# A change to a kernel

A Trainium2 kernel in raw Bass. Each change is traced through the code before it is run; then its result is given, and at the end why.

## The inputs

The reference program's inputs, by name, type and shape:

~~~text
x: float32 [16, 1024, 512]
ctx_1024: float32 [16, 64, 512]
fside_Bx16_0: float32 [16, 16]
L0_xattn_ln1_w: float32 [512]
L0_xattn_ln1_b: float32 [512]
L0_xattn_ln2_w: float32 [512]
L0_xattn_ln2_b: float32 [512]
L0_xattn_Wq: float32 [512, 1024]
L0_xattn_Wkv: float32 [512, 2048]
L0_xattn_Wout: float32 [1024, 512]
L0_ffn_weight: float32 [512, 512]
L0_ffn_aux_weight1: float32 [512, 512]
L0_ffn_aux_weight2: float32 [512, 512]
L0_ffn_bias: float32 [512]
~~~

## The kernel

This version passes the check below. Parts that the changes do not touch are left out, as marked.

~~~python
from contextlib import ExitStack
import numpy as np
import concourse.bass as bass
from concourse import mybir
F32 = mybir.dt.float32
F32R = mybir.dt.float32r
ALU = mybir.AluOpType
ACT = mybir.ActivationFunctionType
AX_XY = mybir.AxisListType.XY
P = 128
BANK = 512
EPS = 1e-5
B, ROWS, D = 16, 1024, 512
CTX, H, DH = 64, 16, 64
INNER = H * DH
PAIRS = H // 2
DC = D // P
TPB = ROWS // P
T = B * TPB
RING = 8
SCALE = DH ** -0.5
assert DH == CTX == P // 2 and D == BANK and INNER == 2 * BANK and TPB == 8 == RING
# ... lines 23 to 28 stand in the diff
    xT_t = x_turned
    out_t = out.rearrange("b (n p) d -> (b n) p d", p=P)
    with ExitStack() as ctx:
        def sb(name, cols, dt=F32):
            return ctx.enter_context(nc.sbuf_tensor(name, [P, cols], dt))
        def sem(name):
            return ctx.enter_context(nc.semaphore(name))
        M_hi, M_lo = sb("M_hi", DC * INNER, F32R), sb("M_lo", DC * INNER, F32R)
        N_hi, N_lo = sb("N_hi", PAIRS * D, F32R), sb("N_lo", PAIRS * D, F32R)
# ... lines 38 to 55 stand in the diff
        var1, var2 = sb("var1", 1), sb("var2", 1)
        rs1, rs2 = sb("rs1", 1), sb("rs2", 1)
# ... lines 58 to 69 stand in the diff
        stage = [take(2 * D) for _ in range(3)]
        ctx_in = [take(D) for _ in range(3)]
# ... lines 72 to 92 stand in the diff
        def passes(eng, ps, pairs, wait_lo=None, last=True):
            n = 0
            for sh, _, mh, ml in pairs:
                for mv in (mh, ml):
                    mm = eng.matmul(ps, sh, mv, start=(n == 0), stop=False)
                    n += 1
            if wait_lo:
                wait_lo()
            for k, (_, sl, mh, _) in enumerate(pairs):
                mm = eng.matmul(ps, sl, mh, start=False, stop=(k == len(pairs) - 1))
            return mm
        RING_W = 5
        stage = stage + [stage_more[:, i * 2 * D:(i + 1) * 2 * D] for i in range(2)]
        wk_v = wkv.rearrange("(k p) (s n) -> s k p n", p=P, s=2)
        pairs_of = lambda w: w.rearrange("(g k p) n -> g p k n", p=P, k=2)
        A1, A2, W = pairs_of(aux1T), pairs_of(aux2), pairs_of(ffn_wT)
        WQ, WO = pairs_of(wqT), pairs_of(wout)
        chunks = []
# ... lines 111 to 119 stand in the diff
        CHUNKS = len(chunks)
        turn_bank, prod_ps = banks[0:4], banks[4:8]
        CTX_TILES = B * CTX // P
        pe_steps = [("mix", 0), ("mix", 1), ("turn", 0), ("w3", 0), ("w3", 1), ("turn", 1),
                    ("w3", 2), ("turn", 2), ("w3", 3), ("turn", 3)]
        steps = [("split", 0), ("split", 1), ("stats", 0), ("norm", 0), ("split", 2), ("split", 3),
                 ("center", 4), ("center", 5), ("split", 4), ("a12", 0), ("a12", 1), ("split", 5),
                 ("a12", 2), ("a12", 3), ("turn", 0), ("load", 3), ("stats", 1), ("norm", 1), ("split", 6),
# ... lines 128 to 145 stand in the diff
        CENTERED = {c: n for n, c in enumerate((4, 5, *range(WQ_FIRST, WQ_FIRST + 4)))}
        s_wbn, s_wag, s_wc = sem("s_wbn"), sem("s_wag"), sem("s_wc")
        s_bq, s_fold, s_fac = sem("s_bq"), sem("s_fold"), sem("s_fac")
        s_shi, s_slo = sem("s_shi"), sem("s_slo")
        s_cbn, s_cag, s_cv, s_crs, s_cz, s_czw, s_czb = (sem(n) for n in (
# ... lines 151 to 156 stand in the diff
                cut = lambda y: y.rearrange("p (k r) -> p k r", k=DC)
                return [cut(y[:, :])[:, :, i * P:(i + 1) * P] for y in (N_hi, N_lo)] + [cut(turn_bank[i % 4][:])]
            hi, lo, col = (Wq_hi, Wq_lo, 2048) if step == "a12" else (W3_hi, W3_lo, 0)
            return [y[:, col + i * D:col + (i + 1) * D] for y in (hi, lo)] + [prod_ps[i][:]]
        sems_of = {"a12": s_a12, "w3": s_w3, "turn": s_turn}
        ctx_t = ctx_rows.rearrange("(n p) d -> n p d", p=P)
        def setup_sp(sp):
# ... lines 164 to 168 left out
                sp.dma_start(dst, src).then_inc(s_stage[c % RING_W], 16)
            def load_row(row, dst, s):
# ... lines 171 to 176 stand in the diff
            load_chunk(2)
            load_row(ln1_w, ln1_w_row, s_ln1)
# ... lines 179 to 183 left out
            for step, i in steps:
# ... lines 185 to 191 left out
                if step == "w3" and i == 0:
# ... lines 193 to 195 left out
                    sp.dma_start(fs, fs_cols).then_inc(s_rows, 16)
                if step == "kv":
                    which, half, p = kv_where(i)
# ... lines 199 to 219 stand in the diff
            pool.memset(eps2[:], EPS).then_inc(s_const, 1)
            pool.wait_ge(s_const, 3)
            for step, i in steps:
# ... lines 223 to 226 left out
                if step == "norm":
# ... lines 228 to 231 left out
                    pool.tensor_tensor(z, z, ln1_w_row, ALU.mult).then_inc(s_czw, 1)
                    pool.wait_ge(s_czw, i + 1)
                    pool.tensor_tensor(z, z, ln1_b_row, ALU.add).then_inc(s_czb, 1)
                if step == "center":
                    n = CENTERED[i]
                    pool.wait_ge(s_wag, 2 * n + 2)
# ... lines 238 to 250 stand in the diff
                    if i in CENTERED:
                        act.wait_ge(s_wc, CENTERED[i] + 1)
                    else:
                        act.wait_ge(s_stage[i % RING_W], 16 * (i // RING_W + 1))
# ... lines 255 to 283 stand in the diff
                    dve.wait_ge(s_ctx[i % 3], 16 * (i // 3 + 1))
                    dve.bn_stats(bn1, ctx_in[i % 3]).then_inc(s_cbn, 1)
# ... lines 286 to 288 left out
                    dve.tensor_scalar(var1[:], mv1[:, 1:2], EPS, None, ALU.add).then_inc(s_cv, 1)
# ... lines 290 to 293 left out
                if step == "split":
                    _, hi, lo, col, _ = chunks[i]
# ... lines 296 to 319 left out
                if step == "center":
                    dve.wait_ge(s_stage[i % RING_W], 16 * (i // RING_W + 1))
                    if i >= WQ_FIRST:
                        dve.wait_ge(s_fold, i - WQ_FIRST + 1)
                    at_least(dve, s_wc, CENTERED[i] - 1)
                    for k in range(2):
                        n = 2 * CENTERED[i] + k
                        at_least(dve, s_wag, n)
                        dve.bn_stats(bn_w, stage[i % RING_W][:, k * D:(k + 1) * D]).then_inc(s_wbn, 1)
# ... lines 329 to 344 stand in the diff
                    ks = (2 * i, 2 * i + 1)
                    st = lambda y, k: y[:, k * D + m * P:k * D + (m + 1) * P]
                    mo = lambda y, k: y[:, k * D:(k + 1) * D]
# ... lines 348 to 351 left out
                    pe.wait_ge(s_slo, 2 * i + 2)
                    for m in range(4):
                        for k in ks:
                            pe.matmul(prod_ps[m][:], st(M_hi, k), mo(Wq_lo, k), start=False, stop=False)
                            mm = pe.matmul(prod_ps[m][:], st(M_lo, k), mo(Wq_hi, k), start=False, stop=(k == 3))
                        if i == 1:
                            mm.then_inc(s_a12[0], 1)
                if step == "w3":
# ... lines 360 to 363 left out
                    mo = lambda y, k: y[:, 2048 + k * D:2048 + (k + 1) * D]
                    passes(pe, prod_ps[i][:], [(st(M_hi, k), st(M_lo, k), mo(Wq_hi, k), mo(Wq_lo, k))
                                               for k in range(DC)]).then_inc(s_w3[0], 1)
                if step == "turn":
# ... lines 368 to 371 left out
                    for k in range(DC):
                        tr = pe.transpose(turn_bank[i % 4][:, k * P:(k + 1) * P], ctx_in[i % 3][:, k * P:(k + 1) * P], ident)
                    tr.then_inc(s_turn[0], 1)
# ... lines 375 to 394 stand in the diff
        s_kin, s_vin = sem("s_kin"), sem("s_vin")
# ... lines 396 to 402 stand in the diff
        s_sum, s_inv, s_p = two("s_sum"), two("s_inv"), two("s_p")
        s_pw, s_pr = two("s_pw"), two("s_pr")
        s_pt, s_pTh, s_pTl = two("s_pt"), two("s_pTh"), two("s_pTl")
# ... lines 406 to 434 stand in the diff
            src = kv_scratch[which].rearrange("q p b j -> b p q j")[bass.ds(b, 1)].rearrange("o p q j -> (o p) q j")
            sp.dma_start(kvf.rearrange("p (q j) -> p q j", j=CTX), src).then_inc(s, 16)
        def load_k(sp, b):
            at_least(sp, s_vp, b)
            load_kv(sp, 0, b, s_kin)
# ... lines 440 to 473 stand in the diff
        def m_ps(c, s):
            return fold_ps[c % 4][:].rearrange("p (i s a j) -> p i s a j", i=2, s=2, j=J2)[:, :, s]
        def m_part(y, c, dt=F32R):
            dc, g = m_where(c)
            cols = half_of(y[:, dc * INNER:(dc + 1) * INNER].bitcast(dt), g // 2)
            return cols.rearrange("p (a k j) -> p k a j", a=4, j=J2)[:, 2 * (g % 2):2 * (g % 2) + 2]
        def m_bank_read(pe, b8, c):
            if c % 2:
                pe.wait_ge(s_mlv, b8 + c // 2 + 1)
# ... lines 483 to 485 left out
        def fold_m_pe(pe, b8, cs, free=lambda c: None):
            for c in cs:
                if c == 0:
                    pe.wait_ge(s_kp, b8 // 8 + 1)
                if c < 4:
                    free(c)
                else:
                    m_bank_read(pe, b8, c - 4)
                dc, g = m_where(c)
                for i in range(2):
# ... lines 496 to 509 stand in the diff
                if c % 2 == 0:
                    k = c // 2
                    if k >= 2:
                        act.wait_ge(s_mlg, b8 + k - 1)
                    act.copy(in_pairs(m_cross[k % 2]), m_ps(c, 1)).then_inc(s_mq, 1)
                act.copy(m_part(M_hi, c), m_ps(c, 0)).then_inc(s_mh, 1)
        def m_dve(dve, b8, cs):
# ... lines 517 to 524 stand in the diff
                dve.tensor_tensor(rest, m_ps(c, 0), m_part(M_hi, c, F32), ALU.subtract).then_inc(s_mr, 1)
                if c % 2:
                    dve.wait_ge(s_mr, 2 * b8 + c + 1)
                    dve.tensor_tensor(m_part(M_lo, c), m_ps(c, 1), rest, ALU.add).then_inc(s_mlv, 1)
        def m_pool(pool, b8, ks):
            for k in ks:
                pool.wait_ge(s_mr, 2 * b8 + 2 * k + 1)
                pool.wait_ge(s_mq, b8 + k + 1)
                pool.tensor_tensor(m_part(M_lo, 2 * k), in_pairs(m_rest_g[k % 2]), in_pairs(m_cross[k % 2]),
                                   ALU.add).then_inc(s_mlg, 1)
        def fold_n_pe(pe, b8, ps, free):
            pe.wait_ge(s_vp, b8 // 8 + 1)
            for p in ps:
                if p < 4:
                    free(p)
# ... lines 540 to 546 stand in the diff
                act.copy(dst(c), fold_ps[c % 4][:]).then_inc(done, 1)
        def fold_lo(dve, b8, cs, produced, done, hi, lo):
# ... lines 549 to 562 stand in the diff
            act.activation(junk_ps[:], src, ACT.Identity, accum_out=st[:, 0:1]).then_inc(s_sum, 1)
            act.wait_ge(s_sum, u + 1)
            act.activation(st[:, 1:2], st[:, 0:1], ACT.Identity, scale=-1.0 / D).then_inc(s_mean, 1)
            act.wait_ge(s_mean, u + 1)
            act.activation(junk_ps[:], src, ACT.Square, bias=st[:, 1:2], accum_out=st[:, 2:3]).then_inc(s_sq, 1)
            act.wait_ge(s_sq, u + 1)
            at_least(act, s_rs, u)
            act.activation(var[:], st[:, 2:3], ACT.Identity, bias=eps[:], scale=mul / D).then_inc(s_var, 1)
# ... lines 571 to 573 left out
        def pow1(pool, u):
# ... lines 575 to 588 stand in the diff
                        attn=not known or 1 <= t <= T, x2=not known or 2 <= t <= T + 1, ffn=not known or t >= 3,
                        fold_m=m == 7 and (not known or t + 1 < T), fold_n=m == 0 and (not known or t < T),
                        more=not known or t + TPB < T)
        def ended(t, m):
            return not isinstance(t, int) or t >= 3
        def slot_sp(sp, t, m):
            has = parts(t, m)
            fetch = not isinstance(t, int) or t + 2 < T
# ... lines 597 to 604 stand in the diff
                load_v(sp, (t + 3) // 8)
            if has["x2"]:
                sp.wait_ge(s_x2w, 16 * (t - 1))
                for a in range(4):
                    src = x2_scratch[m % 2].rearrange("(g r) (a c) -> a r g c", g=4, a=4)[a]
                    dst = x2_moved[a * J2:(a + 1) * J2, :].rearrange("p (g c) -> p g c", g=4)
                    sp.dma_start(dst, src).then_inc(s_x2r, 16)
            if has["scores"]:
# ... lines 613 to 618 stand in the diff
                    for a in range(4):
# ... lines 620 to 622 left out
            if has["ffn"]:
                sp.wait_ge(s_y, t - 2)
                r = (m - 3) % RING
                sp.dma_start(out_t[bass.ds(t - 3, 1), :, :].rearrange("o p d -> (o p) d"), xr[r]).then_inc(s_xout[r], 16)
            if fetch:
                load_x(sp, t + 2, (m + 2) % RING)
        def slot_pe(pe, t, m):
            has = parts(t, m)
            first = isinstance(t, int) and t == 0
            if has["scores"]:
                pe.wait_ge(s_xTh, t + 1)
                for q in range(2):
# ... lines 635 to 642 left out
                    st = lambda y, k: y[:, k * P:(k + 1) * P]
                    passes(pe, S_ps[q][:], [(st(xT_hi, k), st(xT_lo, k), mo(M_hi, k), mo(M_lo, k)) for k in range(DC)],
                           (lambda: pe.wait_ge(s_xTl, t + 1)) if q == 0 else None).then_inc(s_sc[q], 1)
            def chain():
                pe.wait_ge(s_x2Th, t - 2)
                at_least(pe, s_fb, t - 3)
                st = lambda y, k: y[:, k * P:(k + 1) * P]
                mo = lambda y, k: y[:, k * D:(k + 1) * D]
                def before_lo():
                    if has["fold_m"]:
                        fold_m_pe(pe, t + 1, (0, 1), lambda c: pe.wait_ge(s_sb[c], t + 1))
# ... lines 654 to 662 stand in the diff
                at_least(pe, s_x2, t - 1)
                if m == 1:
                    pe.wait_ge(s_nl, t + 7)
            if first:
                fold_n_pe(pe, t, range(4), lambda c: pe.wait_ge(s_sb[c], t + 1) if c < 2 else None)
            folds = ((2, 3, 4), (5, 6, 7), (8, 9, 10, 11), (12, 13, 14, 15))
            for q in range(2):
# ... lines 670 to 677 stand in the diff
                        for mv in (N_hi, N_lo):
                            pe.matmul(O_ps[:], pT_hi[:, k * P:(k + 1) * P], n_cols(mv, k),
# ... lines 680 to 682 left out
                if has["attn"]:
                    pe.wait_ge(s_pTl[q], t)
                    for k in ks:
                        mm = pe.matmul(O_ps[:], pT_lo[:, k * P:(k + 1) * P], n_cols(N_hi, k), start=False, stop=(k == 7))
# ... lines 687 to 690 left out
        def slot_act(act, t, m):
# ... lines 692 to 701 left out
            if has["ffn"]:
                act.wait_ge(s_x2t, t - 2)
                at_least(act, s_f, t - 3)
                act.copy(x2T_hi[:], turned[:]).then_inc(s_x2Th, 1)
            if has["x2"]:
                act.wait_ge(s_x2, t - 1)
                layernorm_stats(act, xr[(m - 2) % RING], st2, var2, eps2, s_xsum2, s_mean2, s_sq2, s_var2, s_rs2, t - 2, 1.0)
            if has["scores"]:
                exp(0)
# ... lines 711 to 732 stand in the diff
                act.wait_ge(s_fb, t - 2)
                act.activation(hid, hid, ACT.Tanh).then_inc(s_th, 1)
# ... lines 735 to 738 left out
        def slot_dve(dve, t, m):
            has = parts(t, m)
            first = isinstance(t, int) and t == 0
            r2 = (m - 2) % RING
# ... lines 743 to 749 stand in the diff
                                         in1=half_of(bias, q), op0=ALU.mult, op1=ALU.add).then_inc(s_sb[q], 1)
            def maximum(q):
                dve.wait_ge(s_sb[q], t + 1)
                dve.tensor_reduce(row_max[m % 2][:, q * H2:(q + 1) * H2], heads(half_of(S[m % 2], q)), AX_XY,
                                  ALU.max).then_inc(s_mx[q], 1)
            def inverse_sums(q):
                hs = slice(q * H2, (q + 1) * H2)
                dve.wait_ge(s_ex[q], t + 1)
                dve.tensor_reduce(row_sum[m % 2][:, hs], heads(half_of(S[m % 2], q)), AX_XY, ALU.add).then_inc(s_sum[q], 1)
# ... lines 759 to 816 left out
            if ended(t, m):
# ... lines 818 to 820 left out
                dve.scalar_tensor_tensor(out=hid, in0=F_ps[:], scalar=rs2[:, 0:1], in1=ffn_bias_row[:],
# ... lines 822 to 831 stand in the diff
                fold_lo(dve, t, range(8), *N_fold)
        def slot_pool(pool, t, m):
            has = parts(t, m)
            def subtract_maximum(q):
                pool.wait_ge(s_mx[q], t + 1)
                for h in range(2):
                    s = half_of(S[m % 2], q)[:, h * 256:(h + 1) * 256].rearrange("p (s k j) -> p s k j", s=2, j=J2)
                    row = row_max[m % 2][:, q * H2 + 4 * h:q * H2 + 4 * h + 4].unsqueeze(1).unsqueeze(3)
                    last = pool.tensor_tensor(s, s, row.to_broadcast([P, 2, 4, J2]), ALU.subtract)
                last.then_inc(s_sub[q], 1)
            def normalise(q):
# ... lines 843 to 845 left out
                pool.tensor_tensor(s, s, inv, ALU.mult).then_inc(s_p[q], 1)
# ... lines 847 to 853 left out
                normalise(1)
# ... lines 855 to 861 stand in the diff
                at_least(pool, s_fb, t - 2)
# ... lines 863 to 865 left out
            if ended(t, m):
                pool.wait_ge(s_th, t - 2)
# ... lines 868 to 877 stand in the diff
            with eng.Fori(0, B - 1) as b:
# ... lines 879 to 882 left out
        with nc.Block() as block:
            @block.sync
            def _(sp):
# ... lines 886 to 889 left out
            @block.tensor
# ... lines 891 to 915 stand in the diff
                setup_pool(pool)
# ... lines 917 to 948 left out
~~~

## The check

Each version is built for the chip and then run in the instruction-level simulator with its race detector on. The run must end, and the outputs must be finite and agree with the reference within bounds. A version can fail by a data race, a semaphore race, a deadlock, NaN or inf, wrong values, a read of memory that it has not written, or a refusal by the build. The simulator fills memory that was never written with NaN and refuses most reads of bytes that still belong to an earlier tile.

## Change 1, to the kernel above

~~~diff
--- before.py
+++ after.py
@@ -23,6 +23,7 @@
 def build(nc, x, x_turned, ctx_rows, fs_cols, ln1_w, ln1_b, ln2_w, ln2_b, wqT, wkv, wout, ffn_wT, aux1T, aux2,
           ffn_bias, ident_in, out):
     p_scratch = nc.dram_tensor("p_scratch", (2, P, INNER), F32, kind="Internal").ap()
+    bias_scratch = nc.dram_tensor("bias_scratch", (B, INNER), F32, kind="Internal").ap()
     x2_scratch = nc.dram_tensor("x2_scratch", (2, P, D), F32, kind="Internal").ap()
     kv_scratch = nc.dram_tensor("kv_scratch", (2, PAIRS, P, B, CTX), F32, kind="Internal").ap()
     x_t = x.rearrange("b (n p) d -> (b n) p d", p=P)
@@ -38,18 +39,14 @@
         Wq_hi, Wq_lo = sb("Wq_hi", PAIRS * D, F32R), sb("Wq_lo", PAIRS * D, F32R)
         Wo_hi, Wo_lo = sb("Wo_hi", PAIRS * D, F32R), sb("Wo_lo", PAIRS * D, F32R)
         W3_hi, W3_lo = sb("W3_hi", DC * D, F32R), sb("W3_lo", DC * D, F32R)
-        bd = sb("bd", PAIRS * 2 * P, F32R)
-        ku_hi, ku_lo = sb("ku_hi", PAIRS * CTX, F32R), sb("ku_lo", PAIRS * CTX, F32R)
+        bdk, bdv = sb("bdk", PAIRS * 2 * P, F32R), sb("bdv", PAIRS * 2 * P, F32R)
         xT_hi, xT_lo = sb("xT_hi", D, F32R), sb("xT_lo", D, F32R)
         x2T_hi, x2T_lo = sb("x2T_hi", D, F32R), sb("x2T_lo", D, F32R)
         with nc.sbuf_tensor("stage_more", [P, 4 * D], F32) as stage_more:
             pass
         pT_hi, pT_lo = sb("pT_hi", INNER, F32R), sb("pT_lo", INNER, F32R)
         p_moved, x2_moved, turned = sb("p_moved", INNER), sb("x2_moved", D), sb("turned", D)
-        half_ones = [sb(f"half_ones{i}", P, F32R) for i in range(2)]
         ffn_bias_row = sb("ffn_bias_row", D)
-        F_fac = sb("F_fac", B * PAIRS)
-        U_fac = sb("U_fac", B * PAIRS)
         minus_half = sb("minus_half", 1)
         st1, st2 = sb("st1", 3), sb("st2", 3)
         eps1, eps2 = sb("eps1", 1), sb("eps2", 1)
@@ -58,12 +55,12 @@
         row_max = [sb(f"row_max{i}", H) for i in range(2)]
         row_sum = [sb(f"row_sum{i}", H) for i in range(2)]
         row_inv = [sb(f"row_inv{i}", 2 * H) for i in range(2)]
-        area = sb("area", 19 * D)
+        area = sb("area", 18 * D)
         def carve():
             at = [0]
             def take(cols):
                 at[0] += cols
-                assert at[0] <= 19 * D
+                assert at[0] <= 18 * D
                 return area[:, at[0] - cols:at[0]]
             return take
         take = carve()
@@ -72,21 +69,24 @@
         kv_out = [take(D) for _ in range(2)]
         ln1_w_row, ln1_b_row, ln2_w_row, ln2_b_row = (take(D) for _ in range(4))
         ident, fs, bq, bn1, bn_w, mv1, mv_w = (take(n) for n in (P, B * PAIRS, PAIRS, 6, 6, 2, 8))
+        F_fac, U_fac = take(B * PAIRS), take(B * PAIRS)
+        ku, bias_out = ctx_in[0:2], ln2_b_row
+        head_ones = bdv[:, 0:P]
+        ku_hi, ku_lo = (x2T_hi, x2T_lo), (xT_hi, xT_lo)
         take = carve()
         xr = [take(D) for _ in range(4)]
         S = [take(INNER) for _ in range(2)]
-        xT = [take(D) for _ in range(2)]
-        hid = take(D)
+        xT, hid = take(D), take(D)
         bias = take(INNER)
-        kvf, kus = take(PAIRS * CTX), take(PAIRS * CTX)
+        kvf, m_rest = take(PAIRS * CTX), take(PAIRS * CTX)
         xr = xr + [take(D) for _ in range(RING - 4)]
         m_rest_v, m_cross, m_rest_g = ([y[:, i * 2 * P:(i + 1) * 2 * P] for i in range(2)]
-                                       for y in (kus, S[0][:, 0:BANK], S[0][:, BANK:INNER]))
+                                       for y in (m_rest, S[0][:, 0:BANK], S[0][:, BANK:INNER]))
         banks = [ctx.enter_context(nc.psum_tensor(f"bank{i}", [P, BANK], F32)) for i in range(8)]
         S_ps = banks[0:2]
-        spare_ps, junk_ps, O_ps, F_ps = banks[4:8]
+        junk_ps, O_ps, F_ps = banks[5:8]
         fold_ps = banks[0:4]
-        bias_ps = (O_ps, spare_ps)
+        kb_ps = banks[0:2]
         def at_least(eng, s, n):
             if not isinstance(n, int) or n > 0:
                 eng.wait_ge(s, n)
@@ -111,9 +111,9 @@
         for g in range(2):
             chunks += [(A1[g], M_hi, M_lo, g * 1024, None), (A2[g], Wq_hi, Wq_lo, g * 1024, None)]
         chunks += [(W[g], M_hi, M_lo, 2048 + g * 1024, None) for g in range(2)]
-        chunks += [(wk_v[0, k], Wo_hi, Wo_lo, k * 1024, None) for k in range(4)]
-        WV_FIRST = len(chunks)
-        chunks += [(wk_v[1, k], M_hi, M_lo, k * 1024, "w3") for k in range(4)]
+        chunks += [(wk_v[1, k], Wo_hi, Wo_lo, k * 1024, None) for k in range(4)]
+        WK_FIRST = len(chunks)
+        chunks += [(wk_v[0, k], M_hi, M_lo, k * 1024, "w3") for k in range(4)]
         WQ_FIRST = len(chunks)
         chunks += [(WQ[g], Wq_hi, Wq_lo, g * 1024, "w3") for g in range(4)]
         chunks += [(WO[g], Wo_hi, Wo_lo, g * 1024, "k") for g in range(4)]
@@ -128,18 +128,21 @@
                  ("stats", 2), ("norm", 2), ("w3", 0), ("split", 7), ("w3", 1), ("turn", 1), ("load", 4),
                  ("stats", 3), ("norm", 3), ("split", 8), ("w3", 2), ("turn", 2), ("load", 5), ("split", 9),
                  ("w3", 3), ("turn", 3), ("load", 6), ("stats", 4), ("norm", 4)]
-        beside = {0: [("split", 10), ("stats", 5), ("norm", 5)], 1: [("split", 11)],
-                  2: [("turn", 4), ("load", 7), ("stats", 6), ("norm", 6)], 3: [("split", 12)],
-                  4: [("turn", 5), ("stats", 7), ("norm", 7)], 5: [("split", 13)], 6: [("turn", 6)], 8: [("turn", 7)],
-                  18: [("factors", 0)], 21: [("k0", 0)], 29: [("x0", 0)]}
+        beside = {0: [("split", 10), ("stats", 5), ("norm", 5)], 1: [("split", 11), ("load", 7), ("stats", 6), ("norm", 6)],
+                  2: [("turn", 4), ("stats", 7), ("norm", 7)], 3: [("split", 12)], 4: [("turn", 5)],
+                  5: [("turn", 6), ("split", 13)], 6: [("turn", 7)],
+                  24: [("k0_load", 0)], 28: [("k0", 0)], 29: [("x0", 0)]}
         for g in range(4):
             beside[(9, 10, 12, 14)[g]] = [("fold", g), ("center", WQ_FIRST + g)]
             beside[11 + 2 * g] = [("split", WQ_FIRST + g)]
-            beside[25 + g] = [("split", WQ_FIRST + 4 + g)]
+            beside[(20, 22, 25, 27)[g]] = [("split", WQ_FIRST + 4 + g)]
+        beside[15] += [("factors", 0)]
         for n in range(4 * PAIRS):
-            pe_steps += [("kv", n)] + ([("turn", 4 + n // 2)] if n in (1, 3, 5, 7) else [])
+            pe_steps += [("kv", n)] + ([("turn", {1: 4, 3: 5, 4: 6, 6: 7}[n])] if n in (1, 3, 4, 6) else [])
+            pe_steps += [("kb", n - 18)] if n >= 18 else []
             steps += [("kv", n)] + beside.get(n, [])
-        kv_where = lambda n: ((n // 8) % 2, n // 16, n % 8)
+        pe_steps += [("kb", 14), ("kb", 15)]
+        kv_where = lambda n: (1 - n // 16, (n // 8) % 2, n % 8)
         s_const, s_ones, s_ident, s_ln1, s_rows = (sem(n) for n in ("s_const", "s_ones", "s_ident", "s_ln1", "s_rows"))
         s_stage = [sem(f"s_stage{i}") for i in range(RING_W)]
         s_ctx = [sem(f"s_ctx{i}") for i in range(3)]
@@ -151,6 +154,7 @@
             "s_cbn", "s_cag", "s_cv", "s_crs", "s_cz", "s_czw", "s_czb"))
         s_a12, s_w3, s_turn = ([sem(f"{n}{w}") for w in ("", "_hi", "_lo")] for n in ("s_a12", "s_w3", "s_turn"))
         s_kv, s_kvo = sem("s_kv"), sem("s_kvo")
+        s_ku, s_kuh, s_kul, s_kb, s_kbo, s_kbst = (sem(n) for n in ("s_ku", "s_kuh", "s_kul", "s_kb", "s_kbo", "s_kbst"))
         s_kvst = [sem(f"s_kvst{i}") for i in range(2)]
         def evacuated(step, i):
             if step == "turn":
@@ -171,6 +175,13 @@
                 sp.dma_start(dst, row.rearrange("(a n) -> a n", a=1).to_broadcast([P, D])).then_inc(s, 16)
             def load_ctx(i):
                 sp.dma_start(ctx_in[i % 3], ctx_t[i]).then_inc(s_ctx[i % 3], 16)
+            def store_bias(k):
+                half, p = k // 8, k % 8
+                sp.wait_ge(s_kbo, k + 1)
+                for h in range(2):
+                    rows = bias_scratch[half * 8:half * 8 + 8].rearrange(
+                        "b (q h s k j) -> q k h b s j", q=2, h=2, s=2, k=4)[p // 4, p % 4, h:h + 1]
+                    sp.dma_start(rows, bias_out[h * DH:h * DH + 1, :].rearrange("o (b s j) -> o b s j", b=8, s=2)).then_inc(s_kbst, 16)
             load_chunk(0)
             load_chunk(1)
             load_ctx(0)
@@ -199,21 +210,24 @@
                     sp.wait_ge(s_kvo, i + 1)
                     sp.dma_start(kv_scratch[which, p, :, half * 8:half * 8 + 8, :],
                                  kv_out[i % 2].rearrange("p (b j) -> p b j", b=8)).then_inc(s_kvst[i % 2], 16)
-                if step == "k0":
+                if step == "kv" and i >= 18:
+                    store_bias(i - 18)
+                if step == "k0_load":
                     for q in s_kvst:
-                        sp.wait_ge(q, 16 * 4)
-                    sp.wait_ge(s_fold, 4)
+                        sp.wait_ge(q, 16 * 12)
                     load_k(sp, 0)
                 if step == "x0":
                     sp.wait_ge(s_slo, CHUNKS)
                     load_x(sp, 0, 0)
                     load_x(sp, 1, 1)
-                    sp.wait_ge(s_bq, 2 * 4)
-                    load_xT(sp, 0, 0)
+            load_v(sp, 0)
+            sp.wait_ge(s_kb, 2 * PAIRS)
+            load_xT(sp, 0)
+            store_bias(14)
+            store_bias(15)
             for q in s_kvst:
                 sp.wait_ge(q, 16 * 16)
-            load_xT(sp, 1, 1)
-            load_v(sp, 0)
+            load_bias(sp, 0)
         def setup_pool(pool):
             pool.memset(minus_half[:], -0.5).then_inc(s_const, 1)
             pool.memset(eps1[:], EPS * EPS).then_inc(s_const, 1)
@@ -238,13 +252,16 @@
                     rows = stage[i % RING_W].rearrange("p (k d) -> p k d", k=2)
                     means = mv_w.rearrange("p (i k s) -> p i k s", i=2, k=2)[:, n % 2, :, 0:1].to_broadcast([P, 2, D])
                     pool.tensor_tensor(rows, rows, means, ALU.subtract).then_inc(s_wc, 1)
-                if step == "k0":
-                    pool.wait_ge(s_fac, 3)
-                    k_prepare_pool(pool, 0)
-                    ku_split_lo(pool, 0)
-                if step == "x0":
-                    pow1(pool, 0)
+                if step == "kv" and i >= 16:
+                    k = i - 16
+                    pool.wait_ge(s_kuh, k + 1)
+                    pool.tensor_tensor(ku_lo[k % 2][:], ku[k % 2], ku_hi[k % 2][:].bitcast(F32), ALU.subtract).then_inc(s_kul, 1)
+            pow1(pool, 0)
         def setup_act(act):
+            def bias_evacuate(k):
+                act.wait_ge(s_kb, k + 1)
+                at_least(act, s_kbst, 32 * k)
+                act.copy(bias_out, kb_ps[k % 2][:]).then_inc(s_kbo, 1)
             for step, i in steps:
                 if step == "split":
                     _, hi, _, col, gate = chunks[i]
@@ -255,29 +272,38 @@
                     if gate == "w3":
                         act.wait_ge(s_w3[0], 4)
                     if gate == "k":
-                        act.wait_ge(s_kv, 24)
+                        act.wait_ge(s_kv, 16)
                     act.copy(hi[:, col:col + 1024], stage[i % RING_W]).then_inc(s_shi, 1)
                 if step in sems_of:
                     made, to_hi, _ = sems_of[step]
                     hi, _, ps = evacuated(step, i)
                     act.wait_ge(made, i + 1)
                     act.copy(hi, ps).then_inc(to_hi, 1)
-                if step == "kv":
+                if step == "kv" and i < 16:
                     act.wait_ge(s_kv, i + 1)
                     at_least(act, s_kvst[i % 2], 16 * (i // 2))
                     act.copy(kv_out[i % 2], prod_ps[i % 4][:]).then_inc(s_kvo, 1)
+                if step == "kv" and i >= 16:
+                    k = i - 16
+                    act.wait_ge(s_ku, k + 1)
+                    at_least(act, s_kb, k - 1)
+                    act.copy(ku_hi[k % 2][:], ku[k % 2]).then_inc(s_kuh, 1)
+                    if k >= 2:
+                        bias_evacuate(k - 2)
                 if step == "k0":
                     k_prepare_act(act, 0)
                 if step == "x0":
                     act.wait_ge(s_const, 3)
                     ln1_stats(act, 0, 0)
+            bias_evacuate(14)
+            bias_evacuate(15)
         def setup_dve(dve):
+            for y in (bdk, bdv):
+                dve.memset(y[:].bitcast(F32), 0.0).then_inc(s_ones, 1)
+            dve.wait_ge(s_ones, 2)
             for half in range(2):
-                dve.memset(half_ones[half][:].bitcast(F32), 0.0).then_inc(s_ones, 1)
-            dve.memset(bd[:].bitcast(F32), 0.0).then_inc(s_ones, 1)
-            dve.wait_ge(s_ones, 3)
-            for half in range(2):
-                dve.memset(half_ones[half][half * DH:(half + 1) * DH, :].bitcast(F32), 1.0).then_inc(s_ones, 1)
+                own = slice(half * DH, (half + 1) * DH)
+                dve.memset(bdv[own, own].bitcast(F32), 1.0).then_inc(s_ones, 1)
             for step, i in steps:
                 if step == "stats":
                     at_least(dve, s_cz, i)
@@ -329,16 +355,32 @@
                         dve.wait_ge(s_wbn, n + 1)
                         dve.bn_aggr(mv_w[:, 2 * (n % 4):2 * (n % 4) + 2], bn_w).then_inc(s_wag, 1)
                 if step == "factors":
-                    dve.tensor_scalar(F_fac[:], fs, SCALE, SCALE, ALU.mult, ALU.add).then_inc(s_fac, 1)
+                    dve.tensor_scalar(F_fac, fs, SCALE, SCALE, ALU.mult, ALU.add).then_inc(s_fac, 1)
                     dve.wait_ge(s_fac, 1)
-                    v = lambda a: a[:].rearrange("p (b q) -> p b q", q=PAIRS)
+                    v = lambda a: a.rearrange("p (b q) -> p b q", q=PAIRS)
                     dve.tensor_tensor(v(U_fac), v(F_fac), bq.unsqueeze(1).to_broadcast([P, B, PAIRS]),
                                       ALU.mult).then_inc(s_fac, 1)
                     dve.wait_ge(s_fac, 2)
-                    dve.scalar_tensor_tensor(out=U_fac[:], in0=fs, scalar=SCALE, in1=U_fac[:],
+                    dve.scalar_tensor_tensor(out=U_fac, in0=fs, scalar=SCALE, in1=U_fac,
                                              op0=ALU.mult, op1=ALU.add).then_inc(s_fac, 1)
+                if step == "kv" and i >= 16:
+                    k = i - 16
+                    half, p = k // 8, k % 8
+                    if k == 0:
+                        dve.wait_ge(s_fac, 3)
+                        dve.wait_ge(s_turn[0], CTX_TILES)
+                    by_batch = lambda a: a.rearrange("p (b j) -> p b j", b=8)
+                    of_head = lambda a: a.rearrange("p (b q) -> p q b", q=PAIRS)[:, p, half * 8:half * 8 + 8].unsqueeze(
+                        2).to_broadcast([P, 8, CTX])
+                    dve.wait_ge(s_kv, i + 1)
+                    dve.wait_ge(s_kvo, i)
+                    at_least(dve, s_kul, k - 1)
+                    dve.tensor_tensor(by_batch(ku[k % 2]), by_batch(prod_ps[i % 4][:]), of_head(U_fac), ALU.mult).then_inc(s_ku, 1)
+                    dve.wait_ge(s_kvst[i % 2], 16 * (i // 2))
+                    dve.tensor_tensor(by_batch(kv_out[i % 2]), by_batch(prod_ps[i % 4][:]), of_head(F_fac),
+                                      ALU.mult).then_inc(s_kvo, 1)
                 if step == "k0":
-                    diag_lo(dve, s_kh, s_kp, 0)
+                    diag_lo(dve, bdk, s_kh, s_kp, 0)
         def setup_pe(pe):
             for step, i in pe_steps:
                 if step == "mix":
@@ -375,20 +417,26 @@
                 if step == "kv":
                     which, half, p = kv_where(i)
                     if i == 0:
-                        pe.wait_ge(s_slo, WV_FIRST)
-                    if i == 8:
+                        pe.wait_ge(s_slo, WK_FIRST)
+                    if i == 16:
                         pe.wait_ge(s_slo, WQ_FIRST)
-                    if i in (0, 16):
+                    if i in (0, 8):
                         pe.wait_ge(s_turn[2], 4 + 4 * half)
                     if i < 4:
                         pe.wait_ge(s_w3[2], i + 1)
                     else:
                         pe.wait_ge(s_kvo, i - 3)
-                    w = (M_hi, M_lo) if which else (Wo_hi, Wo_lo)
+                    w = (Wo_hi, Wo_lo) if which else (M_hi, M_lo)
                     st = lambda y, k: y[:, k * INNER + p * P:k * INNER + (p + 1) * P]
                     mo = lambda y, k: y[:, k * 1024 + half * BANK:k * 1024 + (half + 1) * BANK]
                     passes(pe, prod_ps[i % 4][:], [(st(w[0], k), st(w[1], k), mo(N_hi, k), mo(N_lo, k))
                                                    for k in range(DC)]).then_inc(s_kv, 1)
+                if step == "kb":
+                    pe.wait_ge(s_ones, 4)
+                    pe.wait_ge(s_kul, i + 1)
+                    at_least(pe, s_kbo, i - 1)
+                    pe.matmul(kb_ps[i % 2][:], head_ones, ku_hi[i % 2][:], start=True, stop=False)
+                    pe.matmul(kb_ps[i % 2][:], head_ones, ku_lo[i % 2][:], start=False, stop=True).then_inc(s_kb, 1)
         two = lambda name: [sem(f"{name}{i}") for i in range(2)]
         s_xin = [sem(f"s_xin{i}") for i in range(RING)]
         s_xout = [sem(f"s_xout{i}") for i in range(RING)]
@@ -396,7 +444,7 @@
         s_xsum1, s_mean1, s_sq1, s_var1, s_rs1 = (sem(n) for n in ("s_xsum1", "s_mean1", "s_sq1", "s_var1", "s_rs1"))
         s_xsum2, s_mean2, s_sq2, s_var2, s_rs2 = (sem(n) for n in ("s_xsum2", "s_mean2", "s_sq2", "s_var2", "s_rs2"))
         s_x2w, s_x2r, s_x2t = sem("s_x2w"), sem("s_x2r"), sem("s_x2t")
-        s_xT = two("s_xT")
+        s_xT = sem("s_xT")
         s_xTh, s_xTl = sem("s_xTh"), sem("s_xTl")
         s_x2Th, s_x2Tl = sem("s_x2Th"), sem("s_x2Tl")
         s_sc, s_sb, s_mx, s_sub, s_ex = two("s_sc"), two("s_sb"), two("s_mx"), two("s_sub"), two("s_ex")
@@ -406,29 +454,31 @@
         s_o, s_x2, s_f, s_fb, s_th, s_y = (sem(n) for n in ("s_o", "s_x2", "s_f", "s_fb", "s_th", "s_y"))
         s_m, s_mh, s_mr, s_mq, s_mlg, s_mlv = (sem(n) for n in ("s_m", "s_mh", "s_mr", "s_mq", "s_mlg", "s_mlv"))
         s_n, s_nh, s_nl = sem("s_n"), sem("s_nh"), sem("s_nl")
-        s_bi, s_bs = two("s_bi"), sem("s_bs")
-        s_ku, s_ks, s_kuh, s_kh, s_kp = (sem(n) for n in ("s_ku", "s_ks", "s_kuh", "s_kh", "s_kp"))
-        s_kul = sem("s_kul")
+        s_bin = sem("s_bin")
+        s_kh, s_kp = sem("s_kh"), sem("s_kp")
         s_vh, s_vp = sem("s_vh"), sem("s_vp")
         J2 = CTX // 2
         heads = lambda a: a.rearrange("p (h s k j) -> p h k s j", h=2, s=2, j=J2)
         half_of = lambda a, q: a[:, q * BANK:(q + 1) * BANK]
         H2 = H // 2
-        def diag(part, half):
+        def diag(bd, part, half):
             blocks = bd[half * DH:(half + 1) * DH, :].rearrange("p (q c) -> p q c", c=2 * P)
             return blocks[:, :, part * P + half * CTX:part * P + (half + 1) * CTX]
-        def bd_cols(p, part, n=1):
+        def bd_cols(bd, p, part, n=1):
             return bd[:, (2 * p + part) * P:(2 * p + part + n) * P]
         def dense(y, half):
             return y[half * DH:(half + 1) * DH, :].rearrange("p (q j) -> p q j", j=CTX)
-        def of_batch(y, b):
-            return y[:, bass.ds(b * PAIRS, PAIRS)].unsqueeze(2).to_broadcast([P, PAIRS, CTX])
         def load_x(sp, u, r):
             at_least(sp, s_xout[r], 2 * (u - r) if not isinstance(u, int) else 16 * (u // RING))
             sp.dma_start(xr[r], x_t[bass.ds(u, 1), :, :].rearrange("o p d -> (o p) d")).then_inc(s_xin[r], 16)
-        def load_xT(sp, u, r):
-            at_least(sp, s_xTl, u - 1)
-            sp.dma_start(xT[r], xT_t[bass.ds(u, 1), :, :].rearrange("o p c -> (o p) c")).then_inc(s_xT[r], 16)
+        def load_xT(sp, u):
+            at_least(sp, s_xTl, u)
+            sp.dma_start(xT, xT_t[bass.ds(u, 1), :, :].rearrange("o p c -> (o p) c")).then_inc(s_xT, 16)
+        def load_bias(sp, b):
+            at_least(sp, s_sb[1], 8 * b)
+            if isinstance(b, int) and b == 0:
+                sp.wait_ge(s_kbst, 32 * 16)
+            sp.dma_start(bias, bias_scratch[bass.ds(b, 1), :].to_broadcast([P, INNER])).then_inc(s_bin, 16)
         def x_loaded(eng, u, r):
             eng.wait_ge(s_xin[r], 2 * (u - r) + 16)
         def load_kv(sp, which, b, s):
@@ -440,34 +490,26 @@
         def load_v(sp, b):
             sp.wait_ge(s_kp, b + 1)
             load_kv(sp, 1, b, s_vin)
-        def k_prepare_pool(pool, b):
-            pool.wait_ge(s_kin, 16 * b + 16)
-            q = lambda a: a.rearrange("p (q j) -> p q j", j=CTX)
-            pool.tensor_tensor(q(kus), q(kvf), of_batch(U_fac, b), ALU.mult).then_inc(s_ku, 1)
-            pool.wait_ge(s_ku, b + 1)
-            pool.tensor_tensor(q(kvf), q(kvf), of_batch(F_fac, b), ALU.mult).then_inc(s_ks, 1)
-        def ku_split_lo(pool, b):
-            pool.wait_ge(s_kuh, b + 1)
-            pool.tensor_tensor(ku_lo[:], kus, ku_hi[:].bitcast(F32), ALU.subtract).then_inc(s_kul, 1)
-        def diag_lo(dve, s_hi, s_done, b):
+        def diag_lo(dve, bd, s_hi, s_done, b):
             dve.wait_ge(s_hi, b + 1)
             for half in range(2):
-                last = dve.tensor_tensor(diag(1, half), dense(kvf, half), diag(0, half).bitcast(F32), ALU.subtract)
+                last = dve.tensor_tensor(diag(bd, 1, half), dense(kvf, half), diag(bd, 0, half).bitcast(F32), ALU.subtract)
             last.then_inc(s_done, 1)
         def k_prepare_act(act, b):
-            at_least(act, s_bi[1], b)
-            act.wait_ge(s_ku, b + 1)
-            act.copy(ku_hi[:], kus).then_inc(s_kuh, 1)
-            at_least(act, s_n, 8 * b)
-            act.wait_ge(s_ks, b + 1)
+            act.wait_ge(s_kin, 16 * b + 16)
+            at_least(act, s_m, 16 * b)
+            if isinstance(b, int):
+                act.wait_ge(s_ones, 4)
             for half in range(2):
-                last = act.copy(diag(0, half), dense(kvf, half))
+                last = act.copy(diag(bdk, 0, half), dense(kvf, half))
             last.then_inc(s_kh, 1)
         def v_prepare_act(act, b):
             act.wait_ge(s_vin, 16 * b + 16)
-            act.wait_ge(s_m, 16 * b + 16)
+            if isinstance(b, int):
+                act.wait_ge(s_kb, 2 * PAIRS)
+            at_least(act, s_n, 8 * b)
             for half in range(2):
-                last = act.copy(diag(0, half), dense(kvf, half))
+                last = act.copy(diag(bdv, 0, half), dense(kvf, half))
             last.then_inc(s_vh, 1)
         m_where = lambda c: ((c // 2) % 4, 2 * (c // 8) + c % 2)
         in_pairs = lambda a: a.rearrange("p (i a j) -> p i a j", i=2, j=J2)
@@ -496,14 +538,9 @@
                     p = 2 * g + i
                     st = lambda y: y[:, p * D + dc * P:p * D + (dc + 1) * P]
                     ps = fold_ps[c % 4][:, i * 2 * P:(i + 1) * 2 * P]
-                    pe.matmul(ps, st(Wq_hi), bd_cols(p, 0, 2), start=True, stop=False)
-                    mm = pe.matmul(ps[:, 0:P], st(Wq_lo), bd_cols(p, 0), start=False, stop=True)
+                    pe.matmul(ps, st(Wq_hi), bd_cols(bdk, p, 0, 2), start=True, stop=False)
+                    mm = pe.matmul(ps[:, 0:P], st(Wq_lo), bd_cols(bdk, p, 0), start=False, stop=True)
                 mm.then_inc(s_m, 1)
-        def bias_pe(pe, b8):
-            pe.wait_ge(s_kul, b8 // 8 + 1)
-            for half in range(2):
-                pe.matmul(bias_ps[half][:], half_ones[half][:], ku_hi[:], start=True, stop=False)
-                pe.matmul(bias_ps[half][:], half_ones[half][:], ku_lo[:], start=False, stop=True).then_inc(s_bi[half], 1)
         def m_act(act, b8, cs):
             for c in cs:
                 act.wait_ge(s_m, 2 * b8 + c + 1)
@@ -517,8 +554,6 @@
             for c in cs:
                 k = c // 2
                 rest = in_pairs((m_rest_v if c % 2 else m_rest_g)[k % 2])
-                if c == 1:
-                    dve.wait_ge(s_kul, b8 // 8 + 1)
                 if k >= 2:
                     dve.wait_ge(s_mlv if c % 2 else s_mlg, b8 + k - 1)
                 dve.wait_ge(s_mh, 2 * b8 + c + 1)
@@ -540,7 +575,7 @@
                 else:
                     pe.wait_ge(s_nl, b8 + p - 3)
                 mo = lambda y: y[:, p * D:(p + 1) * D]
-                passes(pe, fold_ps[p % 4][:], [(bd_cols(p, 0), bd_cols(p, 1), mo(Wo_hi), mo(Wo_lo))]).then_inc(s_n, 1)
+                passes(pe, fold_ps[p % 4][:], [(bd_cols(bdv, p, 0), bd_cols(bdv, p, 1), mo(Wo_hi), mo(Wo_lo))]).then_inc(s_n, 1)
         def fold_hi(act, b8, cs, produced, done, dst):
             for c in cs:
                 act.wait_ge(produced, b8 + c + 1)
@@ -549,14 +584,6 @@
             for c in cs:
                 dve.wait_ge(produced, b8 + c + 1)
                 dve.tensor_tensor(lo(c), fold_ps[c % 4][:], hi(c).bitcast(F32), ALU.subtract).then_inc(done, 1)
-        def bias_copy(act, b8):
-            for half in range(2):
-                act.wait_ge(s_bi[half], b8 // 8 + 1)
-                for q in range(2):
-                    cols = half_of(bias, q).rearrange("p (h s k j) -> p h k s j", h=2, s=2, j=J2)[:, half]
-                    made = bias_ps[half][:].rearrange("p (q k s j) -> p q k s j", q=2, s=2, j=J2)[:, q]
-                    last = act.copy(cols, made)
-            last.then_inc(s_bs, 1)
         n_cols = lambda y, c: y[:, c * D:(c + 1) * D]
         N_fold = (s_nh, s_nl, lambda c: n_cols(N_hi, c), lambda c: n_cols(N_lo, c))
         def layernorm_stats(act, src, st, var, eps, s_sum, s_mean, s_sq, s_var, s_rs, u, mul):
@@ -575,14 +602,14 @@
             pool.wait_ge(s_var1, u + 1)
             at_least(pool, s_sb[1], u)
             pool.tensor_tensor(rs1[:], var1[:], minus_half[:], ALU.pow).then_inc(s_rs1, 1)
-        def xT_split_hi(act, u, r):
-            act.wait_ge(s_xT[r], 8 * (u - r) + 16)
+        def xT_split_hi(act, u):
+            act.wait_ge(s_xT, 16 * u + 16)
             at_least(act, s_sc[1], u)
-            act.copy(xT_hi[:], xT[r]).then_inc(s_xTh, 1)
-        def xT_split_lo(eng, u, r):
+            act.copy(xT_hi[:], xT).then_inc(s_xTh, 1)
+        def xT_split_lo(eng, u):
             eng.wait_ge(s_xTh, u + 1)
             at_least(eng, s_sc[1], u)
-            eng.tensor_tensor(xT_lo[:], xT[r], xT_hi[:].bitcast(F32), ALU.subtract).then_inc(s_xTl, 1)
+            eng.tensor_tensor(xT_lo[:], xT, xT_hi[:].bitcast(F32), ALU.subtract).then_inc(s_xTl, 1)
         def parts(t, m):
             known = isinstance(t, int)
             return dict(scores=not known or t < T, following=not known or t + 1 < T,
@@ -597,8 +624,8 @@
             if has["x2"]:
                 sp.wait_ge(s_x2, t - 1)
                 sp.dma_start(x2_scratch[m % 2], xr[(m - 2) % RING]).then_inc(s_x2w, 16)
-            if fetch:
-                load_xT(sp, t + 2, m % 2)
+            if has["more"] and m == 7:
+                load_bias(sp, (t + 1) // 8)
             if has["more"] and m == 3:
                 load_k(sp, (t + 5) // 8)
             if has["more"] and m == 5:
@@ -613,6 +640,10 @@
                 for q in range(2):
                     sp.wait_ge(s_p[q], t + 1)
                     sp.dma_start(p_scratch[m % 2][:, q * BANK:(q + 1) * BANK], half_of(S[m % 2], q)).then_inc(s_pw[q], 16)
+                if isinstance(t, int) and t == 0:
+                    load_xT(sp, 1)
+                if fetch:
+                    load_xT(sp, t + 2)
                 for q in range(2):
                     sp.wait_ge(s_pw[q], 16 * t + 16)
                     at_least(sp, s_pt[q], t)
@@ -654,9 +685,6 @@
                     pe.wait_ge(s_x2Tl, t - 2)
                 passes(pe, F_ps[:], [(st(x2T_hi, k), st(x2T_lo, k), mo(W3_hi, k), mo(W3_lo, k)) for k in range(DC)],
                        before_lo).then_inc(s_f, 1)
-            if has["fold_m"]:
-                pe.wait_ge(s_x2, t - 1)
-                bias_pe(pe, t + 1)
             if has["ffn"]:
                 chain()
             if has["attn"]:
@@ -670,8 +698,6 @@
                 ks = range(4 * q, 4 * q + 4)
                 if has["fold_m"]:
                     fold_m_pe(pe, t + 1, folds[2 * q])
-                    if q == 0:
-                        pe.wait_ge(s_bs, (t + 1) // 8 + 1)
                 if has["attn"]:
                     pe.wait_ge(s_pTh[q], t)
                     for k in ks:
@@ -711,22 +737,21 @@
             if has["attn"]:
                 pT_hi_part(0)
             if has["following"]:
-                xT_split_hi(act, t + 1, (m + 1) % 2)
+                xT_split_hi(act, t + 1)
             if first:
                 fold_hi(act, t, range(6), s_n, s_nh, N_fold[2])
             if has["scores"]:
                 exp(1)
             if has["fold_m"]:
                 m_act(act, t + 1, range(2))
-                bias_copy(act, t + 1)
             if has["attn"]:
                 pT_hi_part(1)
             if has["following"]:
                 ln1_stats(act, t + 1, (m + 1) % RING)
-            if has["fold_n"] and not first:
-                v_prepare_act(act, t // 8)
             if has["more"] and m == 4:
                 k_prepare_act(act, (t + 4) // 8)
+            if has["more"] and m == 6:
+                v_prepare_act(act, (t + 2) // 8)
             if has["fold_m"]:
                 m_act(act, t + 1, range(2, 10))
             if ended(t, m):
@@ -743,7 +768,7 @@
             def read_scores(q):
                 dve.wait_ge(s_sc[q], t + 1)
                 if m == 0 and q == 0:
-                    dve.wait_ge(s_bs, t // 8 + 1)
+                    dve.wait_ge(s_bin, 2 * t + 16)
                     dve.wait_ge(s_mlg, t + 8)
                 dve.wait_ge(s_rs1, t + 1)
                 dve.scalar_tensor_tensor(out=half_of(S[m % 2], q), in0=S_ps[q][:], scalar=rs1[:, 0:1],
@@ -822,10 +847,10 @@
                                          op0=ALU.mult, op1=ALU.add).then_inc(s_fb, 1)
             if has["fold_m"]:
                 m_dve(dve, t + 1, range(4, 6))
-            if has["fold_n"] and not first:
-                diag_lo(dve, s_vh, s_vp, t // 8)
             if has["more"] and m == 4:
-                diag_lo(dve, s_kh, s_kp, (t + 4) // 8)
+                diag_lo(dve, bdk, s_kh, s_kp, (t + 4) // 8)
+            if has["more"] and m == 6:
+                diag_lo(dve, bdv, s_vh, s_vp, (t + 2) // 8)
             if has["fold_m"]:
                 m_dve(dve, t + 1, range(6, 16))
             if has["fold_n"] and not first:
@@ -855,7 +880,7 @@
             if has["fold_m"]:
                 m_pool(pool, t + 1, range(1, 3))
             if has["following"]:
-                xT_split_lo(pool, t + 1, (m + 1) % 2)
+                xT_split_lo(pool, t + 1)
                 pow1(pool, t + 1)
             if has["x2"]:
                 pool.wait_ge(s_var2, t - 1)
@@ -868,10 +893,6 @@
                 pool.tensor_tensor(xr[(m - 3) % RING], xr[(m - 3) % RING], hid, ALU.add).then_inc(s_y, 1)
             if has["fold_m"]:
                 m_pool(pool, t + 1, range(5, 8))
-            if has["more"] and m == 3:
-                k_prepare_pool(pool, (t + 5) // 8)
-            if has["more"] and m == 4:
-                ku_split_lo(pool, (t + 4) // 8)
         def run(eng, slot):
             for t in range(3):
                 slot(eng, t, t)
@@ -891,25 +912,25 @@
             def _(pe):
                 setup_pe(pe)
                 pe.wait_ge(s_slo, CHUNKS)
+                pe.wait_ge(s_kbo, 2 * PAIRS)
                 fold_m_pe(pe, 0, range(16))
                 pe.wait_ge(s_kvo, 4 * PAIRS)
-                bias_pe(pe, 0)
                 run(pe, slot_pe)
             @block.scalar
             def _(act):
                 setup_act(act)
                 m_act(act, 0, range(8))
-                xT_split_hi(act, 0, 0)
+                xT_split_hi(act, 0)
                 m_act(act, 0, range(8, 16))
-                bias_copy(act, 0)
                 v_prepare_act(act, 0)
                 run(act, slot_act)
             @block.vector
             def _(dve):
                 setup_dve(dve)
                 m_dve(dve, 0, range(16))
-                xT_split_lo(dve, 0, 0)
-                diag_lo(dve, s_vh, s_vp, 0)
+                xT_split_lo(dve, 0)
+                diag_lo(dve, bdv, s_vh, s_vp, 0)
+                dve.wait_ge(s_kul, 2 * PAIRS)
                 run(dve, slot_dve)
             @block.gpsimd
             def _(pool):
~~~

### Trace

1. Hunks, in order.
- A `bias_scratch` DRAM tensor is added.
- `bd` splits into `bdk` and `bdv`. `half_ones` and the old `ku_hi/ku_lo` go. `F_fac` and `U_fac` move into `area`, which shrinks from 19D to 18D.
- New aliases: `ku = ctx_in[0:2]`, `bias_out = ln2_b_row`, `head_ones = bdv[:, 0:P]`, `ku_hi = (x2T_hi, x2T_lo)`, `ku_lo = (xT_hi, xT_lo)`. `xT` becomes one buffer. `kb_ps` is banks 0 and 1.
- Wv now goes through `Wo` first, and Wk through `M` second. `beside` and `pe_steps` are reordered, and "kb" steps are added.
- SP gains `store_bias`, `k0_load`, `load_bias` and a new tail. Pool, ACT and DVE gain work for kv steps 16 to 31.
- `s_xT` becomes a single semaphore, and the `load_xT` calls move. `load_xT(sp, 1, 1)` leaves setup and `load_xT(sp, 1)` enters `slot_sp` at t == 0.
- The K and V preparation moves to slots m = 4 and m = 6. `bias_pe`, `bias_copy` and `k_prepare_pool` go.

2. Area sums. First carve: stage 6D, ctx_in 3D, kv_out 2D, rows 4D make 15D. Small pieces are 128+128+8+6+6+2+8 = 286, plus 256 for the factors, so 8222 columns against 18D = 9216. Second carve: 4D+2D+2D+D+D+2D+D+D+4D = 18D exactly. Both asserts hold.

3. Does the Wv/Wk swap keep weights and gates aligned? Chunks 6–9 are Wv, 10–13 Wk, WK_FIRST = 10, WQ_FIRST = 14. `kv_where(0)` gives which = 1, using `Wo`; `kv_where(16)` gives which = 0, using `M`. PE waits `s_slo` 10 at i = 0 and 14 at i = 16. The Wo reload gate `act.wait_ge(s_kv, 16)` covers the last reader of Wv, i = 15. Aligned.

4. Reordered turns. PE issues turn 4, 5, 6, 7 after kv 1, 3, 4, 6; ACT and DVE take them after kv 2, 4, 5, 6. kv 4 needs `s_kvo` 1 and kv 6 needs 3, and ACT reaches both without a later turn. kv 8 needs `s_turn[2]` 8, reached by DVE after kv 6. No cycle appears among the printed waits; the wait inside "load" is left out.

5. Who frees `ku`, `ku_hi` and `ku_lo`?
- DVE at k = 0 waits `s_turn[0]` 8, so the transposes have read `ctx_in`. For k = 2 it waits `s_kul` 1, and Pool's k = 0 read came after ACT's `s_kuh`.
- ACT waits `s_kb` k-1 before rewriting `ku_hi[k % 2]`. Pool follows through `s_kuh`, so `ku_lo` is covered by the same wait.
- The product has one PSUM input and one SBUF input, which is legal on VectorE.

6. Do `s_kvo` increments from ACT and DVE mix? DVE runs `dve.wait_ge(s_kvo, i)` before its own; at i = 16 all 16 ACT increments are in. `s_kvst[0]` at i = 16 must be 128, which is the eight stores 0, 2, …, 14. Ordered.

7. kb. `head_ones` holds ones in its two 64×64 diagonal blocks, with `s_ones` ending at 4, and PE waits for 4. `v_prepare_act` overwrites exactly those blocks, after `s_kb` 16. `bias_evacuate(k)` waits `s_kbst` 32k, two DMAs of 16 per store. For k = 12 that is 384, completed by store 11, which SP issues at step 29 ahead of step 30. The store's view is (1, 8, 2, 32) on both sides. Banks 0 and 1 return to `fold_m_pe` after `pe.wait_ge(s_kbo, 2 * PAIRS)`.

8. Can ACT's `junk_ps` write (bank 5) at "x0" collide with DVE's second read of `prod_ps[29 % 4]`, also bank 5? ACT's kv 29 step waits only `s_ku` 14, which precedes that read's end. However, the stats read `xr[0]`, which SP loads only after kv 29's `sp.wait_ge(s_kvo, i + 1)`, i.e. 30. The wait on the load inside `ln1_stats` is on a line left out; given that wait, the bank is free.

9. K and V reload. `k0_load` waits 192 on both `s_kvst`, i.e. stores through 23, so half 0 of K and all of V are in DRAM. `load_v(sp, 0)` waits `s_kp` 1, after DVE's last read of K in `kvf`. `load_bias(sp, 0)` waits `s_kbst` 512 and all `s_kvst`. These close.

10. Single `xT`. The producer list for `s_xT` is: setup issues `load_xT(sp, 0)`, bringing 16. Slot t issues `load_xT(sp, t + 2)`. Only slot 0 issues `load_xT(sp, 1)`. For a middle slot t = 10, ACT's `xT_split_hi(act, 11)` waits `16 * 11 + 16` = 192, i.e. loads 0 to 11; load 11 was issued in slot 9. That works. Slot 0 is different: ACT's `xT_split_hi(act, 1)` waits `s_xT` ≥ 32, which needs load 1, issued in the same slot.

11. Where in slot 0 does SP issue load 1? The printed order under `if has["scores"]` is
`sp.wait_ge(s_p[q], t + 1)` for q = 0 and q = 1, each followed by its `p_scratch` store, and then `if isinstance(t, int) and t == 0: load_xT(sp, 1)`. So SP needs `s_p[1]` ≥ 1 before load 1 leaves.

12. What makes `s_p[1]` reach 1? Pool's `normalise(1)` increments it using the inverse sums, and DVE's `inverse_sums(1)` waits `dve.wait_ge(s_ex[q], t + 1)`, i.e. `s_ex[1]` ≥ 1. The body of `exp` is left out, but `s_ex[1]` belongs to `exp(1)` on ACT. ACT's slot 0 order is printed: `exp(0)`; no attention part at t = 0; then `if has["following"]: xT_split_hi(act, t + 1)`; then `fold_hi`; then `exp(1)`. T = 128, so `following` is true.

13. The loop is therefore: ACT sits at `act.wait_ge(s_xT, 16 * u + 16)` with u = 1, needing 32 and holding 16. SP sits at `s_p[1]` ≥ 1. Pool waits for DVE's inverse of half 1. DVE waits `s_ex[1]`. `exp(1)` stands behind ACT's wait in the same instruction stream. The old code issued load 1 in setup into a second buffer, so the split never depended on slot 0's probabilities. Could an unseen line issue load 1 earlier? The setup tail of SP is printed to its end and holds only load 0. In `slot_sp`, the lines before the `s_p` waits show `load_bias`, `load_k`, `load_v` and the x2 moves, none of which touches `s_xT`.

14. Remaining places. Steady-state `load_xT(t + 2)` waits `s_xTl` t + 2, met by Pool in slot t, whose split does not wait on SP's later work. `load_bias` at m = 7 waits `s_sb[1]` for the current tile, the last reader of `bias`. `bdk` and `bdv` are protected by `s_m` 16b and `s_n` 8b. Nothing there precedes the stall.

15. Weighing. Setup looks ordered on the printed lines. The wait cycle in slot 0 depends on no timing: every schedule reaches it at the first tile. The forecast is that the run stops with ACT, SP, Pool and DVE waiting on each other, before any output is stored.

Verdict before the run: it deadlocks (chance of passing: 4 in 100).

### Result

The version deadlocked.

~~~text
DeadlockException: Deadlock detected!
simulate(): machine quiescent with 45 timeline(s) still parked — deadlock:
  core 0 I-1626: parked on SemWait { wait: SyncWait { sync_type: semaphore, id: 223, ant_name: Some("s_nl"), wait_mode: sem_ge_imm, wait_value: Some(1), wait_reg: None }, receive_overhead_ns: 29 }
  core 0 I-238: parked on SemWait { wait: SyncWait { sync_type: semaphore, id: 197, ant_name: Some("s_p0"), wait_mode: sem_ge_imm, wait_value: Some(1), wait_reg: None }, receive_overhead_ns: 0 }
  core 0 I-3251: parked on SemWait { wait: SyncWait { sync_type: semaphore, id: 178, ant_name: Some("s_xT"), wait_mode: sem_ge_imm, wait_value: Some(32), wait_reg: None }, receive_overhead_ns: 4 }
  core 0 I-4437: parked on SemWait { wait: SyncWait { sync_type: semaphore, id: 222, ant_name: Some("s_nh"), wait_mode: sem_ge_imm, wait_value: Some(1), wait_reg: None }, receive_overhead_ns: 7 }
~~~

## Trying a fix

Steps 10 to 13 found this fault. ACT holds at `s_xT` 32; SP already stops at `s_p0` 1, ahead of step 11's half 1. `s_nh` 1 and `s_nl` 1 wait behind ACT's `fold_hi`. Load 1 must precede slot 0's probability waits.

~~~diff
--- before.py
+++ after.py
@@ -638,9 +638,9 @@
                     sp.dma_start(dst, src).then_inc(s_x2r, 16)
             if has["scores"]:
+                if isinstance(t, int) and t == 0:
+                    load_xT(sp, 1)
                 for q in range(2):
                     sp.wait_ge(s_p[q], t + 1)
                     sp.dma_start(p_scratch[m % 2][:, q * BANK:(q + 1) * BANK], half_of(S[m % 2], q)).then_inc(s_pw[q], 16)
-                if isinstance(t, int) and t == 0:
-                    load_xT(sp, 1)
                 if fetch:
                     load_xT(sp, t + 2)
~~~

Load 1 now waits only for `s_xTl` 1, which DVE raises before `run`, after both splits of tile 0 have read `xT`. It therefore neither overwrites live data nor joins the cycle, and ACT's count reaches 32. Load 2 still follows both probability waits and needs `s_xTl` 2, which Pool can now supply. The remaining risk is a fault in the later slots that the stall hid, above all in the reloads of K, V and `bias`. Chance of passing: 84 in 100.

The patched version passed the check.

The run confirms that load 1's place behind the probability waits was the fault, and that no second fault the check catches lay behind it; the patched version was not run on a chip. The patch cures the fault: two lines move ahead of the loop over `s_p`. It gives up no part of the change: `xT` stays a single buffer. The printed lines show no other place with this slip.

## Why change 1 failed

A load must not stand behind a wait whose fulfilment needs an instruction queued after the wait for that load. Before the change, setup issued load 1 into the second `xT` buffer, ahead of every slot. With one buffer the load needs only `xT_split_lo(dve, 0)`, which also runs before the slots; slot 0's probabilities were never a condition for it.

A chip would hang too (not run): the Trainium skill's page on debugging hangs names an unsatisfiable set of semaphore waits as a cause, and the code has one.

The trace in hindsight. Steps 10 to 12 decided it.

Step 13 is false in "SP sits at `s_p[1]` ≥ 1": SP stopped one half earlier, as the try says. Its "DVE waits `s_ex[1]`" likely fails too: the parked wait on `s_nh` for 1 fits DVE's `fold_lo`. "Pool waits for DVE's inverse of half 1" was a guess on left-out lines, and a doubtful one: `s_p0` never reached 1, so half 0 was not yet normalised. Why half 0 also stalled rests on left-out DVE or Pool lines.

Step 8 rested on a left-out wait in `ln1_stats`, as it said, and step 12 on the left-out body of `exp`. Step 8's "waits only `s_ku` 14" leaves out ACT's waits on `s_kb` 12 and, in `bias_evacuate(11)`, on `s_kbst` 352; neither shows that DVE's second read has ended, so its conclusion is unchanged. The patched version's pass shows no fault the check catches in setup. Step 1 is inexact on K: on ACT and DVE its preparation already stood at m = 4, and Pool's part at m = 3 and 4 went; V's is the one that moved, from m = 0 to m = 6.

To carry over. When a load moves to another place in its queue, as here where a double buffer became single, check that no wait it now stands behind depends on an instruction queued after a wait for that load.
